# A change to a kernel

A Trainium2 kernel in raw Bass. Each change is traced through the code before it is run; then its result is given, and at the end why.

## The inputs

From the reference program:

~~~python
kernel_name = 'mk_audio_tower_d1_tok_aud1d768_r4_e3d906'
~~~

The reference program's inputs, by name, type and shape:

~~~text
x: float32 [64, 40000]
L0_tok_mel_filters: float32 [40, 51]
L0_tok_dct: float32 [13, 40]
L0_tok_w_proj: float32 [13, 192]
L0_tok_b_proj: float32 [192]
L0_attn_wq: float32 [192, 192]
L0_attn_bq: float32 [192]
L0_attn_wk: float32 [192, 192]
L0_attn_bk: float32 [192]
L0_attn_wv: float32 [192, 192]
L0_attn_bv: float32 [192]
L0_attn_wo: float32 [192, 192]
L0_ffn_b2: float32 [192]
L0_ffn_W1: int32 [768, 192]
L0_ffn_b1: int32 [768]
L0_ffn_W2: int32 [192, 768]
L0_ffn_gelu_lut: int32 [64]
~~~

## The kernel

This version passes the check below. Parts that the changes do not touch are left out, as marked.

~~~python
from contextlib import ExitStack
import numpy as np
import concourse.bass as bass
from concourse import mybir
F32 = mybir.dt.float32
BF16 = mybir.dt.bfloat16
I32 = mybir.dt.int32
ALU = mybir.AluOpType
ACT = mybir.ActivationFunctionType
AX = mybir.AxisListType.X
BATCH, AUDIO = 64, 40000
FRAME, HOP = 100, 160
FRAMES = 1 + (AUDIO - FRAME) // HOP
BINS = FRAME // 2 + 1
MELS, MFCC = 40, 13
D, HEADS, HD = 192, 12, 16
F = 768
CODES = 64
ROWS = 2
TB = FRAMES // 2
BLOCKS = 2 * ROWS
NT = BLOCKS * TB
STEPS = BATCH // ROWS
DC = D // 2
CH = HEADS // 2
TRIO = 3
GROUPS = HEADS // TRIO
SLOTS = ROWS * GROUPS
FC = F // 128
VW = 32
KEYS = 3 * TB
MASKED = -1e30
LN_EPS = 1e-5
S_IN, W1_S, W2_S, S_G_IN, S_G_OUT = 0.02, 0.01, 0.01, 0.05, 0.01
ZP_G_IN, ZP_G_OUT = -10, -120
ROUND = 12582912.0
NO_STEP = 1000.0
ACT_CHUNKS = (1, 3, 5)
def code_thresholds():
    scale = np.float32(S_IN * W1_S / S_G_IN)
    a = np.arange(-40000, 1, dtype=np.int64)
    code = np.rint(a.astype(np.float32) * scale).astype(np.int64) + ZP_G_IN + 128
    return np.array([a[np.argmax(code >= k)] for k in range(1, CODES)], np.float32)
def constants():
# ... lines 45 to 50 left out
    return {
# ... lines 52 to 56 left out
        "thresholds": np.tile(code_thresholds()[None], (128, 1)),
        "code_numbers": np.tile(np.arange(1, CODES, dtype=np.float32)[None], (128, 1)),
    }
def audio_tower(nc, a, out, steps=STEPS):
    with ExitStack() as ctx:
        def sb(name, shape, dt=F32):
            return ctx.enter_context(nc.sbuf_tensor(name, shape, dt))
        def psum(name, shape):
            return ctx.enter_context(nc.psum_tensor(name, shape, F32))
        def sem(name):
            return ctx.enter_context(nc.semaphore(name))
# ... lines 68 to 70 left out
        front_ps = psum("front_ps", [128, 512])
# ... lines 72 to 89 left out
        wq = sb("wq", [DC, 2, D])
        wk = sb("wk", [DC, 2, D])
# ... lines 92 to 124 left out
        hid = [sb(f"hid{p}", [TB, BLOCKS, D]) for p in range(2)]
# ... lines 126 to 155 left out
        codes_kept = nc.dram_tensor("codes_kept", (steps, DC, 2, NT), BF16, kind="Internal").ap()
# ... lines 157 to 174 left out
        hid_done = sem("hid_done")
        hid_ready = sem("hid_ready")
        stats1_ready = sem("stats1_ready")
# ... lines 178 to 180 left out
        x1_t_ready = sem("x1_t_ready")
        key_done = sem("key_done")
        key_ready = sem("key_ready")
        qry_done = sem("qry_done")
        qry_ready = sem("qry_ready")
# ... lines 186 to 191 left out
        probs_t_dve = sem("probs_t_dve")
        probs_t_act = sem("probs_t_act")
# ... lines 194 to 201 left out
        hid1_ready = sem("hid1_ready")
# ... lines 203 to 211 left out
        above_act = sem("above_act")
        ffn2_done = sem("ffn2_done")
        result_ready = sem("result_ready")
# ... lines 215 to 222 left out
        LOADS = 20
        HEIGHTS = 1 + 2 * (CODES - 1)
        def if_more_steps(eng, rest_pass, last_wait=None):
            more = eng.value_load(rest_steps[0:1, 0:1], min_val=0, max_val=1)
            with eng.If(more > 0):
                with eng.Fori(0, steps) as s:
                    rest_pass(s)
                if last_wait:
                    eng.wait_ge(*last_wait)
        block = ctx.enter_context(nc.Block())
        @block.sync
        def _(sp):
            def load_frames(s, p, n):
                sp.dma_start(frames[p][:], a["x"][bass.ds(s, 1), :, :, 0:FRAME].rearrange(
                    "s b p w -> p (s b) w")).then_inc(frames_in[p], 16)
            def bring(dst, src, done=weights_in):
                sp.dma_start(dst, src).then_inc(done, 16)
# ... lines 240 to 262 left out
            def store(s, p):
                sp.wait_ge(result_ready, 2 * s + 2)
                sp.dma_start(out[bass.ds(s, 1)].rearrange("s b p f -> p (s b) f"),
                             result[p][:]).then_inc(result_free[p], 16)
            def keep_codes(s):
                sp.dma_start(codes_kept[bass.ds(s, 1)].rearrange("s p c n -> p (s c) n"),
                             codes_t[:]).then_inc(kept_out, 16)
            def rest_pass(s):
                sp.wait_ge(kept_out, 16 * steps + 16 * s)
                sp.dma_start(codes_t[:], codes_kept[bass.ds(s, 1)].rearrange("s p c n -> p (s c) n")
                             ).then_inc(rest_in, 16)
                sp.dma_start(result[0][:], out[bass.ds(s, 1)].rearrange("s b p f -> p (s b) f")
                             ).then_inc(rest_in, 16)
                sp.wait_ge(rest_result, s + 1)
                sp.dma_start(out[bass.ds(s, 1)].rearrange("s b p f -> p (s b) f"),
                             result[0][:]).then_inc(kept_out, 16)
            def iteration(s, p, load=True, back=True):
                if load:
                    sp.wait_ge(frames_turned, s + 1)
                    load_frames(s + 2, p, 0)
                if back:
                    store(s - 1, 1 - p)
                    keep_codes(s - 1)
# ... lines 286 to 300 left out
        def _(pe):
            mm = nc.tensor.matmul
            pe.wait_ge(weights_in, 16 * (LOADS + 2))
            mm(front_ps[0:MELS, 0:D], dct[:], w_proj[:], start=True, stop=True).then_inc(setup_mm, 1)
            pe.wait_ge(weight_casts, 1)
            for j in range(FC):
# ... lines 307 to 314 left out
            def frames_turn(s, p, n):
                pe.wait_ge(frames_in[p], 16 * (n + 1))
                if not (isinstance(s, int) and s == 0):
                    pe.wait_ge(val_ready, 2 * s)
                for t in range(BLOCKS):
                    last = nc.tensor.transpose(front_ps[0:FRAME, t * TB:(t + 1) * TB],
                                               frames[p][:, t, :], ident[0:TB, 0:TB])
                last.then_inc(frames_turned, 1)
            def spectrum(s):
                pe.wait_ge(frames_t_ready, s + 1)
                mm(front_ps[0:2 * BINS, 0:NT], fourier[:], frames_t[:],
                   start=True, stop=True).then_inc(spectrum_done, 1)
            def mel(s):
                pe.wait_ge(power_ready, s + 1)
                mm(front_ps[0:MELS, 0:NT], mel_t[:], power[:],
                   start=True, stop=True).then_inc(mel_done, 1)
            def embed(s, half):
                pe.wait_ge(logmel_ready, s + 1)
                if half:
                    pe.wait_ge(hid_ready, 2 * s + 1)
                for t in range(2):
                    tb = 2 * half + t
                    last = mm(front_ps[0:TB, t * D:(t + 1) * D], logmel[:, tb * TB:(tb + 1) * TB],
                              mel_out[:], start=True, stop=True)
                last.then_inc(hid_done, 1)
            def x1_turn(s, c):
                pe.wait_ge(x1_ready, s + 1)
                if c:
                    pe.wait_ge(x1_t_ready, 2 * s + 1)
                for t in range(BLOCKS):
                    last = nc.tensor.transpose(front_ps[0:DC, t * TB:(t + 1) * TB],
                                               x1[:, t, c * DC:(c + 1) * DC], ident[0:TB, 0:TB])
                last.then_inc(x1_turned, 1)
            def project(s, m, w, before, count, done):
                pe.wait_ge(before, count)
                for c in range(2):
                    last = mm(front_ps[0:DC, 0:NT], w[:, c, m * DC:(m + 1) * DC], x1_t[:, c, :],
                              start=(c == 0), stop=(c == 1))
                last.then_inc(done, 1)
            def values(s, half):
                if half:
                    pe.wait_ge(val_ready, 2 * s + 1)
                else:
                    pe.wait_ge(qry_ready, 4 * s + 3)
                for t in range(2):
                    tb = 2 * half + t
                    for c in range(2):
                        last = mm(front_ps[0:TB, t * D:(t + 1) * D],
                                  x1_t[:, c, tb * TB:(tb + 1) * TB], wv[:, c, :],
                                  start=(c == 0), stop=(c == 1))
                last.then_inc(val_done, 1)
            def front_a(s, p, n, k):
                if k == 0:
                    frames_turn(s, p, n)
                elif k == 1:
                    mel(s)
                elif k == 2:
                    embed(s, 1)
                elif k == 4:
                    x1_turn(s, 1)
                elif k == 5:
                    project(s, 1, wk, key_ready, 2 * s + 1, key_done)
                elif k == 6:
                    project(s, 1, wq, qry_ready, 4 * s + 1, qry_done)
                elif k == 7:
                    values(s, 1)
            def front_b(s, p, n, k):
                if k == 0:
                    spectrum(s)
                elif k == 1:
                    embed(s, 0)
                elif k == 3:
                    x1_turn(s, 0)
                elif k == 4:
                    project(s, 0, wk, x1_t_ready, 2 * s + 2, key_done)
                elif k == 5:
                    project(s, 0, wq, key_ready, 2 * s + 2, qry_done)
                elif k == 6:
                    values(s, 0)
            def logits(s, p, k):
                b, g = k // GROUPS, k % GROUPS
                tok0, tok1 = 2 * b * TB, (2 * b + 1) * TB
                if k == 0:
                    pe.wait_ge(val_ready, 2 * s + 2)
                elif k == 2:
                    pe.wait_ge(qry_ready, 4 * s + 4)
                for t in range(TRIO):
                    if not (isinstance(s, int) and s == 0 and k == 0):
                        pe.wait_ge(exp_done, TRIO * (SLOTS * s + k - 1) + t + 1)
                    hd = TRIO * g + t
                    m = hd // CH
                    mm(logits_ps[0:TB, t, TB:KEYS], ident_b[0:TB, 0:TB], causal[:],
                       start=True, stop=False, skip_group_check=True)
                    mm(logits_ps[0:TB, t, 0:2 * TB], qry[p][:, hd, tok1:tok1 + TB],
                       key[p][:, m, tok0:tok0 + 2 * TB], start=False, stop=False,
                       skip_group_check=True)
                    mm(logits_ps[0:TB, t, 2 * TB:KEYS], qry[p][:, hd, tok0:tok0 + TB],
                       key[p][:, m, tok0:tok0 + TB], start=False, stop=True,
                       skip_group_check=True).then_inc(logits_done, 1)
            def probs_turn(s, k, t):
                n = SLOTS * s + k
                bank = (TRIO * k + t) % 2
                pe.wait_ge(exp_done, TRIO * n + t + 1)
                if t == 2:
                    pe.wait_ge(probs_t_dve, n + 1)
                elif not (isinstance(n, int) and n == 0):
                    pe.wait_ge(probs_t_act, 2 * n - 1 + t)
                for j, at in enumerate((1, 0, 2)):
                    last = nc.tensor.transpose(turned_ps[0:TB, bank, at * TB:(at + 1) * TB],
                                               probs[k % 2][:, t, j * TB:(j + 1) * TB],
                                               ident[0:TB, 0:TB])
                last.then_inc(probs_turned, 1)
            def mix(s, p, k):
                b, g = k // GROUPS, k % GROUPS
                n = SLOTS * s + k
                pe.wait_ge(probs_t_dve, n + 1)
                pe.wait_ge(probs_t_act, 2 * n + 2)
                if g % 2 == 0 and not (isinstance(n, int) and n == 0):
                    pe.wait_ge(mixed_raw_ready, 4 * s + k // 2)
                for t in range(TRIO):
                    hd = TRIO * g + t
                    p_t = probs_t[k % 2]
                    at = (g % 2) * 2 * TB
                    rows = slice(VW * t, VW * (t + 1))
                    mm(mixed_ps[rows, at:at + TB], val[p][:, 2 * b + 1, hd, :],
                       p_t[:, t, 0:TB], start=True, stop=False, skip_group_check=True)
                    last = mm(mixed_ps[rows, at:at + 2 * TB], val[p][:, 2 * b, hd, :],
                              p_t[:, t, TB:KEYS], start=False, stop=True, skip_group_check=True)
                if g % 2:
                    last.then_inc(mixed_done, 1)
            def turn_back(s, c2):
                pe.wait_ge(mixed_raw_ready, 4 * s + c2 + 1)
                if c2:
                    pe.wait_ge(mixed_ready, 4 * s + c2)
                later = not (isinstance(s, int) and s == 0)
                if c2 == 0 and later:
                    pe.wait_ge(hid1_ready, 2 * s)
                elif c2 == 1 and later:
                    pe.wait_ge(above_dve, 3 * s - 1)
                elif c2 == 2:
                    pe.wait_ge(hid1_ready, 2 * s + 1)
                    if later:
                        pe.wait_ge(result_ready, 2 * s - 1)
                elif c2 == 3 and later:
                    pe.wait_ge(result_ready, 2 * s)
                w = TRIO * VW
                for q in range(2):
                    for o in range(2):
                        last = nc.tensor.transpose(
                            back_ps[0:TB, (2 * q + o) * w:(2 * q + o + 1) * w],
                            mixed_raw[:, o, (1 - q) * TB:(2 - q) * TB], ident[0:w, 0:w])
                last.then_inc(mixed_back, 1)
            def mixed_turn(s, b):
                pe.wait_ge(mixed_ready, 4 * s + 2 * b + 2)
                if b == 0 and not (isinstance(s, int) and s == 0):
                    pe.wait_ge(above_dve, 3 * s)
                for c in range(2):
                    for q in range(2):
                        last = nc.tensor.transpose(
                            back_ps[0:DC, (2 * c + q) * TB:(2 * c + q + 1) * TB],
                            mixed[:, q, c * DC:(c + 1) * DC], ident[0:TB, 0:TB])
                last.then_inc(mixed_turned, 1)
            def attn_out(s, b):
                pe.wait_ge(mixed_t_ready, 2 * s + b + 1)
                for q in range(2):
                    for c in range(2):
                        last = mm(back_ps[0:TB, q * D:(q + 1) * D],
                                  mixed_t[:, c, q * TB:(q + 1) * TB], wo[:, c, :],
                                  start=(c == 0), stop=(c == 1))
                last.then_inc(attn_done, 1)
# ... lines 485 to 496 left out
            def ffn1(s, j, attend):
                if j == 0:
                    pe.wait_ge(codes_t_ready, s + 1)
                elif j % 2:
                    pe.wait_ge(above_dve, 3 * s + j // 2 + 1)
                else:
                    pe.wait_ge(above_act, 3 * s + j // 2)
                if attend and j == 3:
                    pe.wait_ge(mixed_ready, 4 * (s + 1) + 2)
                elif attend and j == 5:
                    pe.wait_ge(hid1_ready, 2 * (s + 1) + 1)
                for c in range(2):
                    last = mm(back_ps[:, 0:NT], w1[:, c, j * 128:(j + 1) * 128], codes_t[:, c, :],
                              start=(c == 0), stop=(c == 1))
                last.then_inc(ffn1_done, 1)
            def ffn2(s, half, attend):
                if half:
                    pe.wait_ge(result_ready, 2 * s + 1)
                    if attend:
                        pe.wait_ge(mixed_ready, 4 * (s + 1) + 3)
                else:
                    pe.wait_ge(above_dve, 3 * s + 3)
                    pe.wait_ge(above_act, 3 * s + 3)
                for t in range(2):
                    tb = 2 * half + t
                    for j in range(FC):
                        last = mm(back_ps[0:TB, t * D:(t + 1) * D],
                                  above[:, j, tb * TB:(tb + 1) * TB], w2[:, j, :],
                                  start=(j == 0), stop=(j == FC - 1))
                last.then_inc(ffn2_done, 1)
            def back_a(s, k, attend, back):
                if back:
                    if k == 1:
                        turn_back(s - 1, 3)
                    elif k == 2:
                        attn_out(s - 1, 1)
                    elif k == 4:
                        ffn1(s - 1, 0, attend)
                    elif k == 7:
                        ffn2(s - 1, 0, attend)
                if attend:
                    if k == 3:
                        turn_back(s, 0)
                    elif k == 5:
                        turn_back(s, 1)
                    elif k == 6:
                        mixed_turn(s, 0)
            def back_b(s, k, attend, back):
                if attend:
                    if k == 6:
                        attn_out(s, 0)
                    elif k == 7:
                        turn_back(s, 2)
                if back:
                    if k == 4:
                        ffn1(s - 1, 1, attend)
                    elif k == 5:
                        ffn1(s - 1, 3, attend)
            def back_c(s, k, attend, back):
                if back:
                    if k == 1:
                        mixed_turn(s - 1, 1)
                    elif k == 3:
                        codes_turn(s - 1, attend)
                    elif k == 4:
                        ffn1(s - 1, 2, attend)
                    elif k == 5:
                        ffn1(s - 1, 4, attend)
                    elif k == 6:
                        ffn1(s - 1, 5, attend)
                    elif k == 7:
                        ffn2(s - 1, 1, attend)
            def iteration(s, p, n, front=True, attend=True, back=True):
                for k in range(SLOTS):
                    ps, pk, pp = (s, k - 1, p) if k else (s - 1, SLOTS - 1, 1 - p)
                    lag = (attend and k > 0) or (back and k == 0)
                    if front and k != 4:
                        front_a(s + 1, 1 - p, n, k)
                    if lag:
                        probs_turn(ps, pk, 0)
                        probs_turn(ps, pk, 1)
                    if front and k == 4:
                        front_a(s + 1, 1 - p, n, k)
                    if attend:
                        logits(s, p, k)
                    if lag:
                        probs_turn(ps, pk, 2)
                    back_a(s, k, attend, back)
                    if front and k != 3:
                        front_b(s + 1, 1 - p, n, k)
                    back_b(s, k, attend, back)
                    if lag:
                        mix(ps, pp, pk)
                    back_c(s, k, attend, back)
                    if front and k == 3:
                        front_b(s + 1, 1 - p, n, k)
            iteration(-1, 1, 0, attend=False, back=False)
            iteration(0, 0, 0, back=False)
            with pe.Fori(0, (steps - 2) // 2) as i:
                iteration(2 * i + 1, 1, i + 1)
                iteration(2 * i + 2, 0, i + 1)
            iteration(steps - 1, 1, 0, front=False)
            iteration(steps, 0, 0, front=False, attend=False)
            def rest_pass(s):
                pe.wait_ge(rest_in, 32 * s + 32)
# ... lines 602 to 609 left out
                for tb in range(BLOCKS):
                    bank = (front_ps, back_ps)[tb // 2]
                    for j in range(FC):
                        last = mm(bank[0:TB, (tb % 2) * D:(tb % 2 + 1) * D],
                                  height[:, j, tb * TB:(tb + 1) * TB], w2_f[:, j, :],
                                  start=(j == 0), stop=(j == FC - 1))
                last.then_inc(rest_ffn2, 1)
            pe.wait_ge(result_ready, 2 * steps)
            if_more_steps(pe, rest_pass)
        @block.scalar
        def _(act):
            def power_of(s):
                act.wait_ge(spectrum_done, s + 1)
                nc.scalar.activation(power[:], front_ps[0:2 * BINS, 0:NT],
                                     ACT.Square).then_inc(power_ready, 1)
            def log_of(s):
                act.wait_ge(mel_done, s + 1)
                nc.scalar.activation(logmel[0:MELS, :], front_ps[0:MELS, 0:NT], ACT.Ln,
                                     bias=mel_eps[0:MELS, :]).then_inc(logmel_ready, 1)
            def exp_table(s):
                if not (isinstance(s, int) and s == 0):
                    act.wait_ge(exp_table_in, s)
                nc.scalar.activation(any_exp[:], mel_eps[0:1, :], ACT.Exp
                                     ).then_inc(exp_table_in, 1)
            def keep_hid(s, p, half):
                act.wait_ge(hid_done, 2 * s + half + 1)
                if not (isinstance(s, int) and s < 2):
                    act.wait_ge(hid1_ready, 2 * (s - 2) + half + 1)
                nc.scalar.copy(hid[p][:, 2 * half:2 * half + 2, :],
                               front_ps[0:TB, 0:2 * D].rearrange("p (t d) -> p t d", t=2)
                               ).then_inc(hid_ready, 1)
            def keep_key(s, p, m):
                act.wait_ge(key_done, 2 * s + m + 1)
                nc.scalar.activation(key[p][:, m, :], front_ps[0:DC, 0:NT], ACT.Identity,
                                     bias=bk[:, m:m + 1]).then_inc(key_ready, 1)
            def exponentials(s, k, t):
                n = SLOTS * s + k
                act.wait_ge(max_ready, TRIO * n + t + 1)
                if t == 0:
                    if not (isinstance(n, int) and n < 2):
                        act.wait_ge(probs_turned, TRIO * (n - 1))
                for q, (lo, hi) in enumerate(((2 * TB, KEYS), (0, 2 * TB))):
                    last = nc.scalar.activation(probs[k % 2][:, t, lo:hi], logits_ps[0:TB, t, lo:hi],
                                                ACT.Exp, bias=neg_max[k % 2][:, q, t:t + 1])
                last.then_inc(exp_done, 1)
            def probs_keep(s, k, t):
                act.wait_ge(probs_turned, TRIO * (SLOTS * s + k) + t + 1)
                nc.scalar.copy(probs_t[k % 2][:, t, :], turned_ps[0:TB, (TRIO * k + t) % 2, 0:KEYS]
                               ).then_inc(probs_t_act, 1)
            def raw_keep(s, c2):
                act.wait_ge(mixed_done, 4 * s + c2 + 1)
                if not (isinstance(s, int) and s == 0 and c2 == 0):
                    act.wait_ge(mixed_back, 4 * s + c2)
                nc.scalar.copy(mixed_raw[:].rearrange("p o n -> p (o n)"),
                               mixed_ps[0:TRIO * VW, 0:4 * TB]).then_inc(mixed_raw_ready, 1)
            def mixed_keep(s, b):
                act.wait_ge(mixed_turned, 2 * s + b + 1)
                nc.scalar.copy(mixed_t[:], back_ps[0:DC, 0:4 * TB].rearrange(
                    "p (c n) -> p c n", c=2)).then_inc(mixed_t_ready, 1)
            def signs(s, j):
                act.wait_ge(ffn1_done, FC * s + j + 1)
                nc.scalar.activation(above[:, j, :], back_ps[:, 0:NT], ACT.Sign,
                                     bias=sign_bias[:, j:j + 1]).then_inc(above_act, 1)
            def iteration(s, p, front=True, attend=True, back=True):
                for k in range(SLOTS):
                    ps, pk = (s, k - 1) if k else (s - 1, SLOTS - 1)
                    lag = (attend and k > 0) or (back and k == 0)
                    if front and k == 1:
                        log_of(s + 1)
                    elif front and k == 5:
                        keep_key(s + 1, 1 - p, 1)
                    if attend and k in (3, 5, 7):
                        raw_keep(s, k // 2 - 1)
                    if back and k == 1:
                        raw_keep(s - 1, 3)
                    if lag:
                        probs_keep(ps, pk, 1)
                        probs_keep(ps, pk, 2)
                    if front and k == 0:
                        power_of(s + 1)
                    if front and k == 1:
                        exp_table(s + 1)
                    if attend:
                        exponentials(s, k, 0)
                    if attend and k == 6:
                        mixed_keep(s, 0)
                    if attend:
                        exponentials(s, k, 1)
                    if front:
                        if k == 1:
                            keep_hid(s + 1, 1 - p, 0)
                        elif k == 2:
                            keep_hid(s + 1, 1 - p, 1)
                        elif k == 4:
                            keep_key(s + 1, 1 - p, 0)
                    if back and k == 4:
                        signs(s - 1, 1)
                    if back and k == 5:
                        signs(s - 1, 3)
                    if attend:
                        exponentials(s, k, 2)
                    if back and k == 1:
                        mixed_keep(s - 1, 1)
                    if back and k == 6:
                        signs(s - 1, 5)
            act.wait_ge(pool_setup, 1)
            act.wait_ge(base_ready, 1)
            iteration(-1, 1, attend=False, back=False)
            iteration(0, 0, back=False)
            with act.Fori(0, (steps - 2) // 2) as i:
                iteration(2 * i + 1, 1)
                iteration(2 * i + 2, 0)
            iteration(steps - 1, 1, front=False)
            iteration(steps, 0, front=False, attend=False)
        @block.gpsimd
        def _(pool):
# ... lines 726 to 736 left out
            def inverse_root(var, veps, rstd, chain, at):
                wide = [TB, veps.shape[1]]
                nc.gpsimd.tensor_tensor(veps, var, ln_eps[0:TB, :].to_broadcast(wide),
                                        ALU.add).then_inc(chain, 1)
                pool.wait_ge(chain, at + 1)
                nc.gpsimd.tensor_tensor(rstd, veps, minus_half[0:TB, :].to_broadcast(wide),
                                        ALU.pow).then_inc(chain, 1)
            def root_front(s):
                pool.wait_ge(stats1_ready, 2 * s + 2)
                inverse_root(norm1[:, :, 1], veps1[:], rstd1[:], rstd1_ready, 2 * s)
            def root_back(s, p, b):
# ... lines 748 to 755 left out
            def base_back(s, p, b):
                lo, hi = 2 * b, 2 * b + 2
                if b == 0 and not (isinstance(s, int) and s == 0):
                    pool.wait_ge(result_ready, 2 * s)
                nc.gpsimd.tensor_tensor(hid1_base[:, lo:hi, :], hid1[p][:, lo:hi, :],
                                        base_row[:].unsqueeze(1).to_broadcast([TB, 2, D]),
                                        ALU.add).then_inc(hid1_base_ready, 1)
            def iteration(s, p, front=True, attend=True, back=True):
                if back:
                    root_back(s - 1, 1 - p, 1)
                if front:
                    root_front(s + 1)
                if back:
                    base_back(s - 1, 1 - p, 1)
                if attend:
                    root_back(s, p, 0)
                    base_back(s, p, 0)
# ... lines 773 to 780 left out
        def _(dve):
            v = nc.vector
            chain = [0]
            def link(ins):
                chain[0] += 1
                ins.then_inc(dve_chain, 1)
                dve.wait_ge(dve_chain, chain[0])
# ... lines 788 to 797 left out
            for j in range(FC):
                last = v.tensor_scalar(w2[:, j, :], w2_f[:, j, :], 0.5 if j in ACT_CHUNKS else 1.0,
                                       None, ALU.mult)
            last.then_inc(weight_casts, 1)
            dve.wait_ge(setup_mm, 1)
            v.tensor_copy(mel_out[0:MELS, :], front_ps[0:MELS, 0:D])
            link(v.tensor_tensor(jump[:], lut[:, 1:CODES], lut[:, 0:CODES - 1], ALU.subtract))
            link(v.tensor_scalar(jumps[:], jump[:], 0.0, None, ALU.not_equal))
# ... lines 806 to 825 left out
            link(v.tensor_scalar(base_half[:], base_half[:], S_G_OUT * W2_S, None, ALU.mult))
            v.tensor_tensor(base_row[:], base_half[:], b2[:], ALU.add).then_inc(base_ready, 1)
            def frames_keep(s):
                dve.wait_ge(frames_turned, s + 1)
                v.tensor_scalar(frames_t[:], front_ps[0:FRAME, 0:NT], window[:], None,
                                ALU.mult).then_inc(frames_t_ready, 1)
            def stats_front(s, p):
                for half in range(2):
                    dve.wait_ge(hid_ready, 2 * s + half + 1)
                    for t in (2 * half, 2 * half + 1):
                        last = v.bn_stats(stats1[:, t, :], hid[p][:, t, :])
                last.then_inc(stats1_ready, 1)
            def moments_front(s):
                for t in range(BLOCKS):
                    last = v.bn_aggr(norm1[:, t, :], stats1[:, t, :])
                last.then_inc(stats1_ready, 1)
            def x1_norm(s, p):
                dve.wait_ge(rstd1_ready, 2 * s + 2)
                for t in range(BLOCKS):
                    last = v.tensor_scalar(x1[:, t, :], hid[p][:, t, :], norm1[:, t, 0:1],
                                           rstd1[:, t:t + 1], ALU.subtract, ALU.mult)
                last.then_inc(x1_ready, 1)
            def x1_keep(s, c):
                dve.wait_ge(x1_turned, 2 * s + c + 1)
                v.tensor_copy(x1_t[:, c, :], front_ps[0:DC, 0:NT]).then_inc(x1_t_ready, 1)
            def qry_keep(s, m):
                dve.wait_ge(qry_done, 2 * s + m + 1)
                v.tensor_scalar(qry_all[:, m, :], front_ps[0:DC, 0:NT], bq[:, m:m + 1], None,
                                ALU.add).then_inc(qry_ready, 1)
            def qry_split(s, p, m):
                dve.wait_ge(qry_ready, 4 * s + 2 * m + 1)
                for h in range(CH):
                    last = v.tensor_scalar(qry[p][:, m * CH + h, :], qry_all[:, m, :], own[:, h:h + 1],
                                           None, ALU.mult)
                last.then_inc(qry_ready, 1)
            def val_keep(s, p, half):
                dve.wait_ge(val_done, 2 * s + half + 1)
                for t in range(2):
                    last = v.tensor_tensor(
                        val[p][:, 2 * half + t, :, 0:HD],
                        front_ps[0:TB, t * D:(t + 1) * D].rearrange("p (h d) -> p h d", d=HD),
                        bv[:].rearrange("p (h d) -> p h d", d=HD), ALU.add)
                last.then_inc(val_ready, 1)
            def maxima(s, k):
                for t in range(TRIO):
                    dve.wait_ge(logits_done, TRIO * (SLOTS * s + k) + t + 1)
                    for q, (lo, hi) in enumerate(((2 * TB, KEYS), (0, 2 * TB))):
                        last = v.tensor_reduce(neg_max[k % 2][:, q, t:t + 1],
                                               logits_ps[0:TB, t, lo:hi], AX, ALU.max, negate=True)
                    last.then_inc(max_ready, 1)
            def probs_keep(s, k):
                dve.wait_ge(probs_turned, TRIO * (SLOTS * s + k) + 1)
                v.tensor_copy(probs_t[k % 2][:, 0, :], turned_ps[0:TB, (TRIO * k) % 2, 0:KEYS]
                              ).then_inc(probs_t_dve, 1)
            def divide(s, c2):
                m = c2 % 2
                dve.wait_ge(mixed_back, 4 * s + c2 + 1)
                both = back_ps[0:TB, 0:2 * CH * VW].rearrange("p (q h e) -> p q h e", q=2, e=VW)
                v.reciprocal(inv_sum[:], both[:, :, :, HD]).then_inc(sums_ready, 1)
                dve.wait_ge(sums_ready, 4 * s + c2 + 1)
                v.tensor_tensor(mixed[:, :, m * DC:(m + 1) * DC].rearrange("p q (h d) -> p q h d", d=HD),
                                both[:, :, :, 0:HD],
                                inv_sum[:].unsqueeze(3).to_broadcast([TB, 2, CH, HD]),
                                ALU.mult).then_inc(mixed_ready, 1)
            def attn_keep(s, p, b):
                lo, hi = 2 * b, 2 * b + 2
                dve.wait_ge(attn_done, 2 * s + b + 1)
                v.tensor_tensor(hid1[p][:, lo:hi, :], hid[p][:, lo:hi, :],
                                back_ps[0:TB, 0:2 * D].rearrange("p (t d) -> p t d", t=2),
                                ALU.add).then_inc(hid1_ready, 1)
                dve.wait_ge(hid1_ready, 2 * s + b + 1)
                for t in range(lo, hi):
                    last = v.bn_stats(stats2[:, t, :], hid1[p][:, t, :])
                last.then_inc(stats2_ready, 1)
            def moments_back(b):
                for t in range(2 * b, 2 * b + 2):
                    last = v.bn_aggr(norm2[:, t, :], stats2[:, t, :])
                last.then_inc(stats2_ready, 1)
            def codes_of(s, p, b):
                lo, hi = 2 * b, 2 * b + 2
                dve.wait_ge(rstd2_ready, 6 * s + 3 * b + 3)
                for t in range(lo, hi):
                    last = v.tensor_scalar(x2[:, t, :], hid1[p][:, t, :], norm2[:, t, 0:1],
                                           rstd2[:, t:t + 1], ALU.subtract, ALU.mult)
                last.then_inc(x2_ready, 1)
                dve.wait_ge(x2_ready, 2 * s + b + 1)
                v.tensor_scalar(codes_in[:, lo:hi, :], x2[:, lo:hi, :], ROUND, ROUND,
                                ALU.add, ALU.subtract).then_inc(codes_ready, 1)
            def codes_keep(s):
                dve.wait_ge(codes_turned, s + 1)
                if not (isinstance(s, int) and s == 0):
                    dve.wait_ge(kept_out, 16 * s)
                wide = back_ps[0:DC, :].bitcast(BF16)[:, 0:2 * BLOCKS * (TB + 1)]
                v.tensor_scalar(codes_t[:].rearrange("p c (t n) -> p (c t) n", n=TB),
                                wide.rearrange("p (t n) -> p t n", n=TB + 1)[:, :, 0:TB],
                                127.0, -128.0, ALU.min, ALU.max).then_inc(codes_t_ready, 1)
            def thresholds(s, j):
                dve.wait_ge(ffn1_done, FC * s + j + 1)
                v.tensor_scalar(above[:, j, :], back_ps[:, 0:NT], limit[:, j:j + 1], None,
                                ALU.is_ge).then_inc(above_dve, 1)
            def result_keep(s, p, n, half):
                lo, hi = 2 * half, 2 * half + 2
                dve.wait_ge(ffn2_done, 2 * s + half + 1)
                if half == 0:
                    dve.wait_ge(hid1_base_ready, 2 * s + 2)
                    dve.wait_ge(result_free[p], 16 * n + 16)
                v.scalar_tensor_tensor(result[p][:, lo:hi, :],
                                       back_ps[0:TB, 0:2 * D].rearrange("p (t d) -> p t d", t=2),
                                       tab[0:TB, 3:4], hid1_base[:, lo:hi, :],
                                       ALU.mult, ALU.add).then_inc(result_ready, 1)
            def iteration(s, p, n, front=True, attend=True, back=True):
                for k in range(SLOTS):
                    ps, pk = (s, k - 1) if k else (s - 1, SLOTS - 1)
                    lag = (attend and k > 0) or (back and k == 0)
                    if front:
                        if k == 0:
                            frames_keep(s + 1)
                        elif k == 6:
                            qry_keep(s + 1, 1)
                        elif k == 7:
                            val_keep(s + 1, 1 - p, 1)
                    if front and k == 3:
                        dve.wait_ge(stats1_ready, 2 * s + 3)
                    if attend and k == 7:
                        dve.wait_ge(stats2_ready, 4 * s + 1)
                    if lag:
                        probs_keep(ps, pk)
                    if front and k == 3:
                        moments_front(s + 1)
                    if attend and k == 7:
                        moments_back(0)
                    if front and k == 4:
                        x1_keep(s + 1, 1)
                    if attend:
                        maxima(s, k)
                    if back and k == 3:
                        codes_of(s - 1, 1 - p, 1)
                    if attend and k == 0:
                        qry_split(s, p, 1)
                    if back:
                        if k == 1:
                            divide(s - 1, 3)
                        elif k == 2:
                            attn_keep(s - 1, 1 - p, 1)
                            dve.wait_ge(stats2_ready, 4 * (s - 1) + 3)
                        elif k == 4:
                            thresholds(s - 1, 0)
                        elif k == 7:
                            result_keep(s - 1, 1 - p, n, 0)
                    if attend and k == 3:
                        divide(s, 0)
                    if front and k == 3:
                        x1_norm(s + 1, 1 - p)
                    if attend and k == 5:
                        divide(s, 1)
                    if front:
                        if k == 2:
                            stats_front(s + 1, 1 - p)
                        elif k == 5:
                            qry_keep(s + 1, 0)
                        elif k == 6:
                            val_keep(s + 1, 1 - p, 0)
                    if back and k == 2:
                        moments_back(1)
                    if attend and k == 6:
                        attn_keep(s, p, 0)
                    if attend and k == 7:
                        divide(s, 2)
                    if front and k == 5:
                        qry_split(s + 1, 1 - p, 0)
                    if back:
                        if k == 3:
                            codes_keep(s - 1)
                        elif k == 4:
                            thresholds(s - 1, 2)
                        elif k == 5:
                            thresholds(s - 1, 4)
                        elif k == 7:
                            result_keep(s - 1, 1 - p, n, 1)
                    if front and k == 3:
                        x1_keep(s + 1, 0)
                    if attend and k == 7:
                        codes_of(s, p, 0)
            iteration(-1, 1, 0, attend=False, back=False)
            iteration(0, 0, 0, back=False)
            with dve.Fori(0, (steps - 2) // 2) as i:
                iteration(2 * i + 1, 1, i)
                iteration(2 * i + 2, 0, i)
            iteration(steps - 1, 1, steps // 2 - 1, front=False)
            iteration(steps, 0, steps // 2 - 1, front=False, attend=False)
            def rest_pass(s):
                for j in range(FC):
# ... lines 1018 to 1030 left out
                dve.wait_ge(rest_ffn2, s + 1)
                for half, bank in enumerate((front_ps, back_ps)):
                    lo, hi = 2 * half, 2 * half + 2
                    last = v.scalar_tensor_tensor(
                        result[0][:, lo:hi, :], bank[0:TB, 0:2 * D].rearrange(
# ... lines 1036 to 1063 left out
def kernel(**inputs):
# ... lines 1065 to 1068 left out
    ins = {name: nc.dram_tensor(f"in_{name}", value.shape, mybir.dt.from_np(value.dtype),
                                kind="ExternalInput").ap() for name, value in arrays.items()}
    out = nc.dram_tensor("out", (STEPS, BLOCKS, TB, D), F32, kind="ExternalOutput").ap()
# ... lines 1072 to 1076 left out
~~~

## The check

Each version is built for the chip and then run in the instruction-level simulator with its race detector on. The run must end, and the outputs must be finite and agree with the reference within bounds. A version can fail by a data race, a semaphore race, a deadlock, NaN or inf, wrong values, a read of memory that it has not written, or a refusal by the build. The simulator fills memory that was never written with NaN and refuses most reads of bytes that still belong to an earlier tile.

## Change 1, to the kernel above

~~~diff
--- before.py
+++ after.py
@@ -355,7 +355,7 @@
                 if half:
                     pe.wait_ge(val_ready, 2 * s + 1)
                 else:
-                    pe.wait_ge(qry_ready, 4 * s + 3)
+                    pe.wait_ge(qry_ready, 4 * s + 2)
                 for t in range(2):
                     tb = 2 * half + t
                     for c in range(2):
@@ -371,6 +371,19 @@
                 elif k == 2:
                     embed(s, 1)
                 elif k == 4:
+                    x1_turn(s, 0)
+                elif k == 5:
+                    project(s, 0, wk, x1_t_ready, 2 * s + 2, key_done)
+                elif k == 6:
+                    project(s, 0, wq, key_ready, 2 * s + 2, qry_done)
+                elif k == 7:
+                    values(s, 0)
+            def front_b(s, k):
+                if k == 0:
+                    spectrum(s)
+                elif k == 1:
+                    embed(s, 0)
+                elif k == 4:
                     x1_turn(s, 1)
                 elif k == 5:
                     project(s, 1, wk, key_ready, 2 * s + 1, key_done)
@@ -378,19 +391,6 @@
                     project(s, 1, wq, qry_ready, 4 * s + 1, qry_done)
                 elif k == 7:
                     values(s, 1)
-            def front_b(s, p, n, k):
-                if k == 0:
-                    spectrum(s)
-                elif k == 1:
-                    embed(s, 0)
-                elif k == 3:
-                    x1_turn(s, 0)
-                elif k == 4:
-                    project(s, 0, wk, x1_t_ready, 2 * s + 2, key_done)
-                elif k == 5:
-                    project(s, 0, wq, key_ready, 2 * s + 2, qry_done)
-                elif k == 6:
-                    values(s, 0)
             def logits(s, p, k):
                 b, g = k // GROUPS, k % GROUPS
                 tok0, tok1 = 2 * b * TB, (2 * b + 1) * TB
@@ -427,8 +427,6 @@
             def mix(s, p, k):
                 b, g = k // GROUPS, k % GROUPS
                 n = SLOTS * s + k
-                pe.wait_ge(probs_t_dve, n + 1)
-                pe.wait_ge(probs_t_act, 2 * n + 2)
                 if g % 2 == 0 and not (isinstance(n, int) and n == 0):
                     pe.wait_ge(mixed_raw_ready, 4 * s + k // 2)
                 for t in range(TRIO):
@@ -436,6 +434,10 @@
                     p_t = probs_t[k % 2]
                     at = (g % 2) * 2 * TB
                     rows = slice(VW * t, VW * (t + 1))
+                    if t == 0:
+                        pe.wait_ge(probs_t_dve, n + 1)
+                    else:
+                        pe.wait_ge(probs_t_act, 2 * n + t)
                     mm(mixed_ps[rows, at:at + TB], val[p][:, 2 * b + 1, hd, :],
                        p_t[:, t, 0:TB], start=True, stop=False, skip_group_check=True)
                     last = mm(mixed_ps[rows, at:at + 2 * TB], val[p][:, 2 * b, hd, :],
@@ -454,7 +456,7 @@
                 elif c2 == 2:
                     pe.wait_ge(hid1_ready, 2 * s + 1)
                     if later:
-                        pe.wait_ge(result_ready, 2 * s - 1)
+                        pe.wait_ge(above_act, 3 * s)
                 elif c2 == 3 and later:
                     pe.wait_ge(result_ready, 2 * s)
                 w = TRIO * VW
@@ -512,9 +514,9 @@
             def ffn2(s, half, attend):
                 if half:
                     pe.wait_ge(result_ready, 2 * s + 1)
+                else:
                     if attend:
                         pe.wait_ge(mixed_ready, 4 * (s + 1) + 3)
-                else:
                     pe.wait_ge(above_dve, 3 * s + 3)
                     pe.wait_ge(above_act, 3 * s + 3)
                 for t in range(2):
@@ -535,9 +537,7 @@
                     elif k == 7:
                         ffn2(s - 1, 0, attend)
                 if attend:
-                    if k == 3:
-                        turn_back(s, 0)
-                    elif k == 5:
+                    if k == 5:
                         turn_back(s, 1)
                     elif k == 6:
                         mixed_turn(s, 0)
@@ -545,8 +545,6 @@
                 if attend:
                     if k == 6:
                         attn_out(s, 0)
-                    elif k == 7:
-                        turn_back(s, 2)
                 if back:
                     if k == 4:
                         ffn1(s - 1, 1, attend)
@@ -570,26 +568,26 @@
                 for k in range(SLOTS):
                     ps, pk, pp = (s, k - 1, p) if k else (s - 1, SLOTS - 1, 1 - p)
                     lag = (attend and k > 0) or (back and k == 0)
-                    if front and k != 4:
+                    if front:
                         front_a(s + 1, 1 - p, n, k)
                     if lag:
                         probs_turn(ps, pk, 0)
                         probs_turn(ps, pk, 1)
-                    if front and k == 4:
-                        front_a(s + 1, 1 - p, n, k)
                     if attend:
+                        if k == 3:
+                            turn_back(s, 0)
+                        elif k == 7:
+                            turn_back(s, 2)
                         logits(s, p, k)
                     if lag:
                         probs_turn(ps, pk, 2)
                     back_a(s, k, attend, back)
-                    if front and k != 3:
-                        front_b(s + 1, 1 - p, n, k)
+                    if front:
+                        front_b(s + 1, k)
                     back_b(s, k, attend, back)
                     if lag:
                         mix(ps, pp, pk)
                     back_c(s, k, attend, back)
-                    if front and k == 3:
-                        front_b(s + 1, 1 - p, n, k)
             iteration(-1, 1, 0, attend=False, back=False)
             iteration(0, 0, 0, back=False)
             with pe.Fori(0, (steps - 2) // 2) as i:
@@ -631,13 +629,6 @@
                     act.wait_ge(exp_table_in, s)
                 nc.scalar.activation(any_exp[:], mel_eps[0:1, :], ACT.Exp
                                      ).then_inc(exp_table_in, 1)
-            def keep_hid(s, p, half):
-                act.wait_ge(hid_done, 2 * s + half + 1)
-                if not (isinstance(s, int) and s < 2):
-                    act.wait_ge(hid1_ready, 2 * (s - 2) + half + 1)
-                nc.scalar.copy(hid[p][:, 2 * half:2 * half + 2, :],
-                               front_ps[0:TB, 0:2 * D].rearrange("p (t d) -> p t d", t=2)
-                               ).then_inc(hid_ready, 1)
             def keep_key(s, p, m):
                 act.wait_ge(key_done, 2 * s + m + 1)
                 nc.scalar.activation(key[p][:, m, :], front_ps[0:DC, 0:NT], ACT.Identity,
@@ -676,8 +667,9 @@
                     lag = (attend and k > 0) or (back and k == 0)
                     if front and k == 1:
                         log_of(s + 1)
+                        exp_table(s + 1)
                     elif front and k == 5:
-                        keep_key(s + 1, 1 - p, 1)
+                        keep_key(s + 1, 1 - p, 0)
                     if attend and k in (3, 5, 7):
                         raw_keep(s, k // 2 - 1)
                     if back and k == 1:
@@ -687,8 +679,6 @@
                         probs_keep(ps, pk, 2)
                     if front and k == 0:
                         power_of(s + 1)
-                    if front and k == 1:
-                        exp_table(s + 1)
                     if attend:
                         exponentials(s, k, 0)
                     if attend and k == 6:
@@ -696,12 +686,8 @@
                     if attend:
                         exponentials(s, k, 1)
                     if front:
-                        if k == 1:
-                            keep_hid(s + 1, 1 - p, 0)
-                        elif k == 2:
-                            keep_hid(s + 1, 1 - p, 1)
-                        elif k == 4:
-                            keep_key(s + 1, 1 - p, 0)
+                        if k == 5:
+                            keep_key(s + 1, 1 - p, 1)
                     if back and k == 4:
                         signs(s - 1, 1)
                     if back and k == 5:
@@ -829,6 +815,13 @@
                 dve.wait_ge(frames_turned, s + 1)
                 v.tensor_scalar(frames_t[:], front_ps[0:FRAME, 0:NT], window[:], None,
                                 ALU.mult).then_inc(frames_t_ready, 1)
+            def hid_keep(s, p, half):
+                dve.wait_ge(hid_done, 2 * s + half + 1)
+                if not (isinstance(s, int) and s < 2):
+                    dve.wait_ge(hid1_ready, 2 * (s - 2) + half + 1)
+                v.tensor_copy(hid[p][:, 2 * half:2 * half + 2, :],
+                              front_ps[0:TB, 0:2 * D].rearrange("p (t d) -> p t d", t=2)
+                              ).then_inc(hid_ready, 1)
             def stats_front(s, p):
                 for half in range(2):
                     dve.wait_ge(hid_ready, 2 * s + half + 1)
@@ -853,7 +846,7 @@
                 v.tensor_scalar(qry_all[:, m, :], front_ps[0:DC, 0:NT], bq[:, m:m + 1], None,
                                 ALU.add).then_inc(qry_ready, 1)
             def qry_split(s, p, m):
-                dve.wait_ge(qry_ready, 4 * s + 2 * m + 1)
+                dve.wait_ge(qry_ready, 4 * s + 2 + m)
                 for h in range(CH):
                     last = v.tensor_scalar(qry[p][:, m * CH + h, :], qry_all[:, m, :], own[:, h:h + 1],
                                            None, ALU.mult)
@@ -940,23 +933,28 @@
                     if front:
                         if k == 0:
                             frames_keep(s + 1)
+                        elif k == 2:
+                            hid_keep(s + 1, 1 - p, 1)
+                        elif k == 3:
+                            dve.wait_ge(stats1_ready, 2 * s + 3)
+                        elif k == 4:
+                            x1_keep(s + 1, 0)
                         elif k == 6:
-                            qry_keep(s + 1, 1)
+                            qry_keep(s + 1, 0)
                         elif k == 7:
-                            val_keep(s + 1, 1 - p, 1)
-                    if front and k == 3:
-                        dve.wait_ge(stats1_ready, 2 * s + 3)
+                            val_keep(s + 1, 1 - p, 0)
                     if attend and k == 7:
                         dve.wait_ge(stats2_ready, 4 * s + 1)
                     if lag:
                         probs_keep(ps, pk)
                     if front and k == 3:
                         moments_front(s + 1)
-                    if attend and k == 7:
-                        moments_back(0)
-                    if front and k == 4:
-                        x1_keep(s + 1, 1)
                     if attend:
+                        if k == 3:
+                            divide(s, 0)
+                        elif k == 7:
+                            divide(s, 2)
+                            moments_back(0)
                         maxima(s, k)
                     if back and k == 3:
                         codes_of(s - 1, 1 - p, 1)
@@ -972,26 +970,26 @@
                             thresholds(s - 1, 0)
                         elif k == 7:
                             result_keep(s - 1, 1 - p, n, 0)
-                    if attend and k == 3:
-                        divide(s, 0)
-                    if front and k == 3:
-                        x1_norm(s + 1, 1 - p)
                     if attend and k == 5:
                         divide(s, 1)
                     if front:
-                        if k == 2:
+                        if k == 1:
+                            hid_keep(s + 1, 1 - p, 0)
+                        elif k == 2:
                             stats_front(s + 1, 1 - p)
-                        elif k == 5:
-                            qry_keep(s + 1, 0)
+                        elif k == 3:
+                            x1_norm(s + 1, 1 - p)
+                        elif k == 4:
+                            x1_keep(s + 1, 1)
                         elif k == 6:
-                            val_keep(s + 1, 1 - p, 0)
+                            qry_keep(s + 1, 1)
+                        elif k == 7:
+                            val_keep(s + 1, 1 - p, 1)
                     if back and k == 2:
                         moments_back(1)
                     if attend and k == 6:
                         attn_keep(s, p, 0)
-                    if attend and k == 7:
-                        divide(s, 2)
-                    if front and k == 5:
+                    if front and k == 6:
                         qry_split(s + 1, 1 - p, 0)
                     if back:
                         if k == 3:
@@ -1002,8 +1000,6 @@
                             thresholds(s - 1, 4)
                         elif k == 7:
                             result_keep(s - 1, 1 - p, n, 1)
-                    if front and k == 3:
-                        x1_keep(s + 1, 0)
                     if attend and k == 7:
                         codes_of(s, p, 0)
             iteration(-1, 1, 0, attend=False, back=False)
~~~

### Trace

1. The diff, hunk by hunk.
   - `values`: half 0 waits `qry_ready` 4s+2 instead of 4s+3.
   - `front_a`/`front_b`: re-dealt, so c=0, m=0 and half=0 sit in `front_a` and the others in `front_b`, both at k=4..7. All use bank `front_ps`.
   - `mix`: the two waits move into the t loop (`probs_t_dve`, then `probs_t_act` 2n+t).
   - `turn_back` c2=2: waits `above_act` 3s instead of `result_ready` 2s-1 (`back_ps`).
   - `ffn2`: the `mixed_ready` wait moves from half 1 to half 0.
   - PE `iteration`: `turn_back(s, 0)` and `turn_back(s, 2)` go ahead of `logits`; the special k=3 and k=4 placings go.
   - ACT: `keep_hid` removed, `exp_table` earlier, both `keep_key` calls at k=5.
   - DVE: `hid_keep` added (half 0 at k=1, half 1 at k=2), and `qry_split`, `x1_keep`, `qry_keep`, `val_keep`, `divide` and `moments_back` move.

2. `qry_ready` count. The DVE order per s is `qry_keep(0)`, `qry_keep(1)`, `qry_split(0)` at k=6, then `qry_split(1)` at the next k=0, giving 4s+1, 4s+2, 4s+3, 4s+4. Is each wait met by its intended producer? `project(s, 1, wq, qry_ready, 4 * s + 1, ...)` follows `qry_keep(0)`. `values(s, 0)` at 4s+2 follows the `front_ps` read of `qry_keep(1)`. `qry_split` waits 4s+2+m: 4s+2 for m=0, 4s+3 for m=1. `logits` k=0 reads heads 0..2 (m=0) behind `val_ready` 2s+2, and that `val_keep` comes after `qry_split(0)` on DVE, whose queue the Trainium skill calls strict FIFO. Counts agree.

3. The `front_ps` chain in the new order: `x1_turn(0)` behind `x1_ready`; `x1_turn(1)` behind `x1_t_ready` 2s+1; wk m=0 behind `x1_t_ready` 2s+2; wk m=1 behind `key_ready` 2s+1; wq m=0 behind `key_ready` 2s+2. Each wait names the reader of the bank's previous contents, so no overwrite is open there.

4. `mix` waits. For t=1, `probs_t_act` 2n+1 is the slot's `probs_keep(.., 1)`; for t=2, 2n+2 is `probs_keep(.., 2)`; t=0 waits `probs_t_dve` n+1. Each matmul reads only `p_t[:, t, ...]`, so the per-t waits cover the reads.

5. `back_ps` at k=6 and k=7. The order is `mixed_turn(s,0)`, `attn_out(s,0)`, `ffn1(s-1,5)`, `turn_back(s,2)`, `ffn2(s-1,0)`, `ffn2(s-1,1)`. `turn_back(s,2)` must follow `signs(s-1,5)`, whose count is 3(s-1)+3 = 3s, exactly the new wait. `ffn2(s-1,0)` waits `mixed_ready` 4s+3, which is `divide(s,2)`. That divide now runs on DVE before `maxima(s,7)`, and PE issues `turn_back(s,2)` before `logits(s,7)`, so the orders match.

6. `turn_back(s,0)` before `logits` at k=3: `raw_keep(s,0)` is near the start of ACT's k=3 and needs `mixed_done` 4s+1, from `mix` of slot 1 at PE k=2. `hid1_ready` 2s comes from `attn_keep(s-1,.,1)` at DVE k=2. DVE's `divide(s,0)` before `maxima(s,3)` then matches PE's order. No circle here, provided DVE gets through k=2.

7. The removed `keep_hid` and added `hid_keep`. The waits carried over are `hid_done` 2s+half+1 and, for s not below 2, `hid1_ready` 2(s-2)+half+1. The copy itself is legal: DVE reads PSUM `front_ps` and writes F32 `hid[p]` in SBUF. What changes is the engine that waits. The printed incrementer of `hid1_ready` is `attn_keep`, `ALU.add).then_inc(hid1_ready, 1)`, itself on DVE. Does DVE ever wait for a count that only its own later instruction supplies?

8. DVE `iteration(s, ...)`, k=1: `hid_keep(s + 1, 1 - p, 0)` waits 2(s-1)+1 = 2s-1. That is `attn_keep(s-1,.,0)`, issued at k=6 of the previous iteration. Met.

9. DVE k=2. The first `if front:` block of the slot has `elif k == 2: hid_keep(s + 1, 1 - p, 1)`. Its wait is `hid1_ready` 2((s+1)-2)+1+1 = 2s. The count 2s is made by `attn_keep(s - 1, 1 - p, 1)`, which waits itself on `hid1_ready` 2(s-1)+1+1 = 2s after its add. That call stands in the later block `if back: ... elif k == 2`, after `probs_keep` and `maxima`, in the same slot of the same engine.

10. Numbers by iteration.
    - Iteration -1: `hid_keep(0, 0, 1)`, integer s=0, no wait.
    - Iteration 0: `hid_keep(1, 1, 1)`, integer s=1, no wait; `attn_keep(0, 0, 0)` at k=6 brings `hid1_ready` to 1.
    - First `Fori` trip, `iteration(2 * i + 1, 1, i)` with i=0, so s=1: `hid_keep(2, 0, 1)` gets a loop expression, not an int, so the wait is emitted. At k=1 the half-0 wait is for 1, which is met. At k=2 the half-1 wait is for 2, while the count is 1. The increment to 2 belongs to `attn_keep(0, 0, 1)`, further down DVE's own stream.

11. Could something else raise it? `steps` is BATCH // ROWS = 32, so the loop runs 15 trips and the first one meets this. PE only waits on `hid1_ready` in the printed lines, ACT no longer names it, and `root_back` is left out. `attn_keep` counts the semaphore exactly as 2s+b+1 against its own adds, so another incrementer would spoil that count. The old `keep_hid` held the same wait on ACT, where DVE could proceed to `attn_keep` meanwhile; now the wait blocks the instructions that would satisfy it.

12. Consequences: `maxima(1, 2)` never issues, ACT stops at `exponentials(1, 2, 0)`, and PE at k=3 stops in `probs_turn(1, 2, 0)` on `exp_done`. Nothing on another engine can release DVE.

13. Does any fault come earlier? Iterations -1 and 0 skip the `hid1_ready` wait. In them, x1_turn, key, query and value steps follow the orders in steps 2 and 3, and `keep_key(1)` on ACT k=5 depends on PE's `front_b` after `logits(5)`, which needs only slot 4's exponentials. Nothing earlier was found.

14. Weighing: the other reorderings close by counts. The DVE self-wait at k=2 of iteration s=1 is certain on every schedule and stops the run. The forecast is a deadlock.

Verdict before the run: it deadlocks (chance of passing: 3 in 100).

### Result

The version deadlocked.

~~~text
DeadlockException: Deadlock detected!
simulate(): machine quiescent with 15 timeline(s) still parked — deadlock:
  Core 0: DVE waits for an instruction of its own.
  The program has branches, so an instruction said to be still to come may never run.
  Core 0: DVE is stuck at I-3849 (TensorCopy, kernel.py:822): hid1_ready (Sem143) is 1 and must be >= 2. DVE I-3872 (TensorTensor, kernel.py:886) would add 1, but comes 11 instructions after this wait, on the same engine; 6 more instructions would add to it.
  Core 0: ACT is stuck at I-2733 (TensorCopy, kernel.py:648): probs_turned (Sem132) is 29 and must be >= 30. PE I-636 (Matmult, kernel.py:423) adds 1
~~~

## Trying a fix

Steps 9 and 10 found it: `hid_keep(s + 1, 1 - p, 1)` parks DVE at `hid1_ready` 1, needing 2, before its own `attn_keep(s - 1, 1 - p, 1)`. The repair tried here puts the half-1 copy after that call and before `stats_front`, keeping the buffer-reuse wait.

~~~diff
--- before.py
+++ after.py
@@ -934,6 +934,4 @@
                         if k == 0:
                             frames_keep(s + 1)
-                        elif k == 2:
-                            hid_keep(s + 1, 1 - p, 1)
                         elif k == 3:
                             dve.wait_ge(stats1_ready, 2 * s + 3)
@@ -977,4 +975,5 @@
                             hid_keep(s + 1, 1 - p, 0)
                         elif k == 2:
+                            hid_keep(s + 1, 1 - p, 1)
                             stats_front(s + 1, 1 - p)
                         elif k == 3:
~~~

After the move, `attn_keep` has already raised `hid1_ready` to 2s when `hid_keep` waits for it, and `stats_front` still follows the copy. The next writer of `front_ps`, `x1_turn(s, 0)`, waits for `x1_ready`, which comes later on DVE. `attn_out(s - 1, 1)` needs nothing from the moved copy. The remaining risk is a race or a circular wait that the early stop hid at k=3 to k=7; the printed counts close there, so a pass is likely. Chance of passing: 90 in 100.

The patched version passed the check.

The check confirms that the program ends with the half-1 `hid_keep` after `attn_keep`; the patched version was not run on a chip. The patch cures the circular order: the wait and the copy both stay, on DVE as the change wanted. It gives up the early place, since the copy now follows `maxima` and `attn_keep` in its slot. Handing this half back to ACT should also do (not run), but would undo part of the change.

## Why change 1 failed

The deciding rule is that an engine cannot pass a wait when an increment that it needs can come only from an instruction later in its own stream; the message says so in "DVE waits for an instruction of its own", and the Trainium skill's hang guide names unsatisfiable waits as a cause of hangs. Before the change `keep_hid` waited on ACT, so DVE stayed free to reach `attn_keep`. The failing version should hang a chip too (not run).

The trace in hindsight. Steps 8 to 10 decided it, and they hold.

Step 12 is inexact: "PE at k=3 stops in `probs_turn(1, 2, 0)` on `exp_done`". The message has ACT short of `probs_turned` 30, which is 3·9+2+1, slot 1 of s=1 at t=2. PE therefore had not completed `probs_turn(1, 1, 2)`, which waits `probs_t_dve` 10. That count comes from DVE's `probs_keep` at k=2, behind the stuck wait, so PE stops at k=2. Likewise "ACT stops at `exponentials(1, 2, 0)`" is false: it stops earlier, in `probs_keep(1, 1, 2)`.

Step 11 left `root_back` open. The message counts I-3872 and 6 more instructions that would add to `hid1_ready`. Those seven are as many as the `attn_keep` calls still to come: four in the loop body, I-3872 among them, two in `iteration(steps - 1)` and one in `iteration(steps)`. None is left for `root_back`.

Step 3 is loose in "Each wait names the reader of the bank's previous contents". For `x1_turn(0)` the wait is on `x1_ready`, which `x1_norm` raises after reading `hid[p]`. The reader of the bank is `hid_keep`, which stands ahead of `x1_norm` on DVE, in the patched version too, so the step's conclusion holds.

Step 14 called the other reorderings closed by their counts; the pass of the patched version bears that out in the simulator.

To carry over. When a copy and its wait move to another engine, find who increments that semaphore; if it is only the new engine, the call must come after the increment that completes the count in its program order, checked for every trip from the first one that emits the wait.
